# Cross-attention and block-sparse FFN, then grouped cross-attention and clustered FFN

A Trainium2 kernel in Tile, and a series of changes to it. Each change is traced through the code, then its result is given.

The kernel keeps sixteen 128-row token tiles in SBUF as `X` and updates them through two layers. Layer 0 runs attention per pair of tiles, then an FFN in which `chosen` marks one unit of every 32; the products with `W1` and `W2`, like layer 1's projections, use a seven-product scheme in `winograd`, with operand sums made on GpSimd by `four_sums`. Layer 1 walks 32 units of token group `T` and head group `g`, keeps the weight sums of the first group in DRAM tiles for later groups, and ends in a cluster-gated dense step whose first twelve results wait in `YD`. TensorE writes PSUM banks, VectorE and ScalarE empty them, and DMAs go out from SP. Tile orders the engines from the accesses to each tile, and a tile of a full tag waits until an earlier tile's accessors have finished.

## The inputs

The reference program's inputs, by name, type and shape:

~~~text
x: float32 [32, 64, 512]
ctx_4096: float32 [32, 64, 512]
mask_1x1xSxS2_ff0: float32 [1, 1, 64, 64]
L0_xattn_Wq_w: float32 [512, 512]
L0_xattn_Wq_b: float32 [512]
L0_xattn_Wk_w: float32 [512, 512]
L0_xattn_Wk_b: float32 [512]
L0_xattn_fn_w: float32 [512]
L0_xattn_qn_w: float32 [512]
L0_xattn_kn_w: float32 [512]
L0_ffn_c1_w: float32 [16, 512]
L0_ffn_c2_w: float32 [1792, 16]
L0_ffn_w1: float32 [1792, 512]
L0_ffn_w2t: float32 [1792, 512]
L1_xattn_Wq: float32 [4096, 512]
L1_xattn_Wk: float32 [1024, 512]
L1_xattn_Wv: float32 [1024, 512]
L1_xattn_Wo: float32 [512, 4096]
L1_xattn_q_norm_w: float32 [128]
L1_xattn_k_norm_w: float32 [128]
L1_ffn_weight: float32 [512, 512]
L1_ffn_bias: float32 [512]
L1_ffn_centroids: float32 [64, 512]
L1_ffn_assignments: int32 [512]
~~~

## The kernel

This version passes the check below.

~~~python
from contextlib import ExitStack
import concourse.bass as bass
import concourse.tile as tile
from concourse import mybir
from concourse.masks import make_identity
from concourse._compat import with_exitstack
F32 = mybir.dt.float32
I32 = mybir.dt.int32
AF = mybir.ActivationFunctionType
ALU = mybir.AluOpType
AX = mybir.AxisListType
PSUM = bass.MemoryType.PSUM
P = 128
B = 32
S = 64
D = 512
C = D // P
NT = B * S // P
INTER = 1792
QW = 448
BLK = 32
NBQ = QW // BLK
HC = INTER // 2 // P
RANK = 16
G = 8
J = 4
HD = 128
NCL = 64
@with_exitstack
def tile_kernel(
    ctx: ExitStack,
    tc: tile.TileContext,
    x: bass.AP,
    cnat: bass.AP,
    cT: bass.AP,
    mask: bass.AP,
    wq0: bass.AP,
    wk0: bass.AP,
    bq0: bass.AP,
    bk0: bass.AP,
    fnw: bass.AP,
    cols: bass.AP,
    c1: bass.AP,
    c2: bass.AP,
    w1: bass.AP,
    w2: bass.AP,
    wq1: bass.AP,
    wkv1: bass.AP,
    wo1: bass.AP,
    wd: bass.AP,
    cent: bass.AP,
    bd: bass.AP,
    assign: bass.AP,
    out: bass.AP,
):
    nc = tc.nc
    const = ctx.enter_context(tc.tile_pool(name="const", bufs=1))
    small = ctx.enter_context(tc.tile_pool(name="small", bufs=4))
    xpool = ctx.enter_context(tc.tile_pool(name="xpool", bufs=1))
    ident = const.tile([P, P], F32, name="ident")
    make_identity(nc, ident)
    ones = const.tile([P, 1], F32, name="ones")
    nc.vector.memset(ones, 1.0)
    eps5 = const.tile([P, 1], F32, name="eps5")
    nc.vector.memset(eps5, 1e-5)
    eps6 = const.tile([P, 1], F32, name="eps6")
    nc.vector.memset(eps6, 1e-6)
    down = const.tile([P, BLK], F32, name="down")
    nc.gpsimd.iota(
        down, pattern=[[-1, BLK]], base=BLK, channel_multiplier=0,
        allow_small_or_imprecise_dtypes=True,
    )
    XG = [xpool.tile([P, 4, D], F32, name=f"x_{i}", tag=f"x_{i}") for i in range(4)]
    X = [XG[t // 4][:, t % 4, :] for t in range(NT)]
    dram = ctx.enter_context(tc.tile_pool(name="dram", bufs=1, space=bass.MemoryType.DRAM))
    def ln_stats(mv, t):
        st = small.tile([P, 6], F32, name="st", tag="st")
        nc.vector.bn_stats(st, X[t])
        nc.vector.bn_aggr(mv, st)
    def ln_apply(xn, t, mean, rstd):
        nc.vector.tensor_scalar(xn, X[t], mean, rstd, ALU.subtract, ALU.mult)
    def layernorm(xn, t):
        mv = small.tile([P, 2], F32, name="mv", tag="mv")
        ln_stats(mv, t)
        rs = small.tile([P, 1], F32, name="rs", tag="rs")
        nc.scalar.activation(rs, mv[:, 1:2], AF.Sqrt, bias=eps5)
        nc.vector.reciprocal(rs, rs)
        ln_apply(xn, t, mv[:, 0:1], rs)
    def four_sums(eng, s, w11, w12, w21, w22, right, steps=(0, 1, 2, 3)):
        if right:
            pairs = ((w12, w11), (w22, s[0]), (w22, w12), (w21, s[1]))
        else:
            pairs = ((w21, w22), (s[0], w11), (w11, w21), (w12, s[1]))
        for k in steps:
            op = ALU.add if k == 0 and not right else ALU.subtract
            ins = eng.tensor_tensor(s[k], *pairs[k], op)
        return ins.ins
    ORDER = (1, 5, 6, 2, 7, 3, 4)
    UNUSED = {False: 2, True: 1}
    LEFT = {1: 0, 2: 1, 3: 7, 4: 3, 5: 4, 6: 5, 7: 6}
    RIGHT = {1: 0, 2: 2, 3: 3, 4: 7, 5: 4, 6: 5, 7: 6}
    def winograd(bank, mm, keep, put):
        b1 = bank()
        mm(1, b1, True)
        e1 = keep(0, b1)
        b2 = bank()
        mm(5, b2, True)
        e5 = keep(1, b2)
        mm(6, b1, False)
        u2 = keep(2, b1)
        b3 = bank()
        mm(2, b3, True)
        put(0, 0, b3, e1)
        mm(7, b1, False)
        put(1, 1, b1, e5)
        mm(3, b2, False)
        put(0, 1, b2, u2)
        mm(4, b1, False)
        put(1, 0, b1, None)
    def q_quarter(g, k):
        return wq1[g][:, 2 * (k % 2) : 2 * (k % 2) + 2, 256 * (k // 2) : 256 * (k // 2) + 256]
    def kv_quarter(p, k):
        return wkv1[2 * p + k % 2][:, 2 * (k // 2) : 2 * (k // 2) + 2, :]
    def o_quarter(g, k):
        return wo1[g][:, 2 * (k // 2) : 2 * (k // 2) + 2, 256 * (k % 2) : 256 * (k % 2) + 256]
    def kept(name, n):
        return [
            [dram.tile([P, 2, 256], F32, name=f"{name}_{g}_{k}", tag=f"{name}_{g}_{k}") for k in range(4)]
            for g in range(n)
        ]
    WQS, WKS, WOS = kept("wqs", G), kept("wks", G // 2), kept("wos", G)
    def transposed(ps, src):
        for c in range(C):
            nc.tensor.transpose(ps[:, c, :], src[:, c * P : (c + 1) * P], ident)
    with ExitStack() as l0:
        w1pool = l0.enter_context(tc.tile_pool(name="ffnw1", bufs=1, side="right"))
        C1R = w1pool.tile([P, C, 4, 32], F32, name="C1R")
        C2R = w1pool.tile([P, QW], F32, name="C2R")
        nc.vector.memset(C1R, 0.0)
        def place(n):
            return w1pool.tile([P, 2, QW], F32, name=n, tag=n)
        W1 = [[place(f"w1_{u}_{k}") for k in range(4)] for u in range(2)]
        for u in range(2):
            s = [place(f"w1s_{u}_{k}") for k in range(3)]
            W1[u] += [s[0], s[1], W1[u][UNUSED[True]], s[2]]
        with ExitStack() as pa:
            wpool = pa.enter_context(tc.tile_pool(name="l0w", bufs=1))
            wk = pa.enter_context(tc.tile_pool(name="l0work", bufs=2))
            ps_t = pa.enter_context(tc.tile_pool(name="ps_t", bufs=3, space=PSUM))
            ps_m = pa.enter_context(tc.tile_pool(name="ps_m", bufs=3, space=PSUM))
            ps_s = pa.enter_context(tc.tile_pool(name="ps_s", bufs=2, space=PSUM))
            WQ = wpool.tile([P, C, D], F32, name="WQ")
            WK = wpool.tile([P, C, D], F32, name="WK")
            bq = wpool.tile([P, D], F32, name="bq")
            bk = wpool.tile([P, D], F32, name="bk")
            fnb = wpool.tile([P, D], F32, name="fnb")
            colt = const.tile([P, 14], F32, name="colt")
            wqk = wpool.tile([P, C], F32, name="wqk")
            bmask = wpool.tile([P, P], F32, name="bmask")
            nc.vector.memset(bmask, 0.0)
            nc.vector.memset(bmask[0:S, S:P], -1e30)
            nc.vector.memset(bmask[S:P, 0:S], -1e30)
            def rows_of(i, ap):
                return ap[2 * i * P : (2 * i + 2) * P, :].rearrange("(a p) d -> p a d", p=P)
            def load_tokens(i):
                nc.sync.dma_start(XG[i // 2][:, 2 * (i % 2) : 2 * (i % 2) + 2, :], rows_of(i, x))
            def load_context(i):
                cn = wk.tile([P, 2, D], F32, name=f"cn_{i}", tag="cn", bufs=4)
                nc.sync.dma_start(cn, rows_of(i, cnat))
                return cn
            def load_turned(i):
                ct = wk.tile([P, C, 2 * P], F32, name=f"ct_{i}", tag="ct", bufs=2)
                nc.sync.dma_start(ct, cT[i // 2][:, :, 2 * P * (i % 2) : 2 * P * (i % 2 + 1)])
                return ct
            def norm(i, cn):
                mv = small.tile([P, 2, 2], F32, name="mv2", tag="mv2")
                ss = small.tile([P, 2], F32, name="ss", tag="ss")
                for tt in range(2):
                    ln_stats(mv[:, tt, :], 2 * i + tt)
                    scr = wk.tile([P, D], F32, name="scr", tag="scr", bufs=1)
                    nc.scalar.activation(scr, cn[:, tt, :], AF.Square, accum_out=ss[:, tt : tt + 1])
                rs = small.tile([P, 4], F32, name="rs4", tag="rs4")
                nc.scalar.activation(rs[:, 0:2], mv[:, :, 1], AF.Sqrt, bias=eps5)
                nc.scalar.activation(rs[:, 2:4], ss, AF.Sqrt, bias=eps6, scale=1.0 / D)
                nc.vector.reciprocal(rs, rs)
                xn = wk.tile([P, 2, D], F32, name="xn", tag="xn")
                for tt in range(2):
                    ln_apply(xn[:, tt, :], 2 * i + tt, mv[:, tt, 0:1], rs[:, tt : tt + 1])
                return xn, rs
            def project(i, ct, xn, rs):
                kb = wk.tile([P, 2, D], F32, name=f"kb_{i}", tag="kb")
                qT = wk.tile([P, 2, C, P], F32, name=f"qT_{i}", tag="qT")
                sq = small.tile([P, 4], F32, name="sq4", tag="sq4")
                xT = wk.tile([P, 2, C, P], F32, name="xT", tag="xT")
                qb = wk.tile([P, 2, D], F32, name="qb", tag="qb", bufs=1)
                for tt in range(2):
                    pk = ps_m.tile([P, D], F32, name="pk", tag="pm")
                    for c in range(C):
                        nc.tensor.matmul(
                            pk, ct[:, c, tt * P : (tt + 1) * P], WK[:, c, :], start=c == 0, stop=c == C - 1
                        )
                    nc.vector.scalar_tensor_tensor(
                        kb[:, tt, :], pk, rs[:, 2 + tt : 3 + tt], bk, ALU.mult, ALU.add
                    )
                    scr = wk.tile([P, D], F32, name="scr", tag="scr", bufs=1)
                    nc.scalar.activation(scr, kb[:, tt, :], AF.Square, accum_out=sq[:, 2 + tt : 3 + tt])
                for tt in range(2):
                    pt = ps_t.tile([P, C, P], F32, name="pt", tag="pt")
                    transposed(pt, xn[:, tt, :])
                    nc.scalar.copy(xT[:, tt], pt)
                for tt in range(2):
                    pq = ps_m.tile([P, D], F32, name="pq", tag="pm")
                    for c in range(C):
                        nc.tensor.matmul(pq, xT[:, tt, c, :], WQ[:, c, :], start=c == 0, stop=c == C - 1)
                    nc.vector.tensor_add(qb[:, tt, :], pq, bq)
                    scr = wk.tile([P, D], F32, name="scr", tag="scr", bufs=1)
                    nc.scalar.activation(scr, qb[:, tt, :], AF.Square, accum_out=sq[:, tt : tt + 1])
                for tt in range(2):
                    pt = ps_t.tile([P, C, P], F32, name="ptq", tag="pt")
                    transposed(pt, qb[:, tt, :])
                    nc.scalar.copy(qT[:, tt], pt)
                nc.scalar.activation(sq, sq, AF.Sqrt, bias=eps6, scale=1.0 / D)
                nc.vector.reciprocal(sq, sq)
                return kb, qT, sq
            def attend0(i, cn, rs, kb, qT, sq):
                psc = ps_s.tile([P, 2, P], F32, name="psc", tag="psc")
                s1 = wk.tile([P, 2, P], F32, name="s1", tag="s1")
                for tt in range(2):
                    nc.vector.tensor_scalar(
                        kb[:, tt, :], kb[:, tt, :], sq[:, 2 + tt : 3 + tt], None, ALU.mult
                    )
                    pt = ps_t.tile([P, C, P], F32, name="ptk", tag="pt")
                    transposed(pt, kb[:, tt, :])
                    kT = wk.tile([P, C, P], F32, name="kT", tag="kT")
                    nc.vector.tensor_mul(kT, pt, wqk[:, :, None].to_broadcast([P, C, P]))
                    for c in range(C):
                        nc.tensor.matmul(
                            psc[:, tt, :], qT[:, tt, c, :], kT[:, c, :], start=c == 0, stop=c == C - 1
                        )
                    nc.vector.scalar_tensor_tensor(
                        s1[:, tt, :], psc[:, tt, :], sq[:, tt : tt + 1], bmask, ALU.mult, ALU.add
                    )
                    nc.vector.scalar_tensor_tensor(
                        cn[:, tt, :], cn[:, tt, :], rs[:, 2 + tt : 3 + tt], fnb, ALU.mult, ALU.mult
                    )
                nm = small.tile([P, 2], F32, name="nm", tag="nm")
                nc.vector.tensor_reduce(nm, s1, AX.X, ALU.max, negate=True)
                sm = small.tile([P, 2], F32, name="sm", tag="sm")
                for tt in range(2):
                    nc.scalar.activation(
                        s1[:, tt, :], s1[:, tt, :], AF.Exp,
                        bias=nm[:, tt : tt + 1], accum_out=sm[:, tt : tt + 1],
                    )
                nc.vector.reciprocal(sm, sm)
                pa_t = ps_t.tile([P, 2, P], F32, name="pa_t", tag="pt")
                for tt in range(2):
                    nc.tensor.transpose(pa_t[:, tt, :], s1[:, tt, :], ident)
                aT = wk.tile([P, 2, P], F32, name="aT", tag="aT")
                nc.scalar.copy(aT, pa_t)
                return sm, aT
            def add_values(i, cn, sm, aT):
                for tt in range(2):
                    po = ps_m.tile([P, D], F32, name="po", tag="pm")
                    nc.tensor.matmul(po, aT[:, tt, :], cn[:, tt, :], start=True, stop=True)
                    xt = X[2 * i + tt]
                    nc.vector.scalar_tensor_tensor(xt, po, sm[:, tt : tt + 1], xt, ALU.mult, ALU.add)
            load_tokens(0)
            ct = {0: load_turned(0)}
            for c in range(C):
                nc.sync.dma_start(WK[:, c, :], wk0[:, c, :])
                if c == 0:
                    nc.sync.dma_start(colt, cols)
            cn = {0: load_context(0)}
            for c in range(C):
                nc.sync.dma_start(WQ[:, c, :], wq0[:, c, :])
            nc.sync.dma_start(bk, bk0.to_broadcast([P, D]))
            nc.sync.dma_start(bq, bq0.to_broadcast([P, D]))
            load_tokens(1)
            ct[1], cn[1] = load_turned(1), load_context(1)
            nc.sync.dma_start(fnb, fnw.to_broadcast([P, D]))
            for c in range(C):
                nc.vector.tensor_scalar(WK[:, c, :], WK[:, c, :], colt[:, c : c + 1], None, ALU.mult)
            nc.vector.tensor_mul(wqk, colt[:, C : 2 * C], colt[:, 2 * C : 3 * C])
            nc.vector.tensor_scalar(wqk, wqk, float(D) ** -0.5, None, ALU.mult)
            NP = NT // 2
            ready = norm(0, cn[0])
            held = {}
            for i in range(NP + 2):
                if i + 2 < NP:
                    load_tokens(i + 2)
                    ct[i + 2], cn[i + 2] = load_turned(i + 2), load_context(i + 2)
                if i == 1:
                    for q in range(4):
                        nc.sync.dma_start(C1R[:, :, q, 0:RANK], c1)
                        nc.sync.dma_start(C2R[32 * q : 32 * q + RANK, :], c2[:, q * QW : (q + 1) * QW])
                if 1 <= i < 5:
                    u, kk = (i - 1) // 2, (i - 1) % 2
                    for n in range(2):
                        nc.sync.dma_start(
                            W1[u][2 * kk + n],
                            w1[:, 2 * kk : 2 * kk + 2, (2 * u + n) * QW : (2 * u + n + 1) * QW],
                        )
                if i in (4, 6):
                    w = W1[(i - 4) // 2]
                    four_sums(nc.gpsimd, w[4:], *w[:4], True)
                if i < NP:
                    xn, rs = ready
                    done = project(i, ct.pop(i), xn, rs)
                    held[i] = (rs, *done)
                if i + 1 < NP:
                    ready = norm(i + 1, cn[i + 1])
                if 2 <= i:
                    add_values(i - 2, cn.pop(i - 2), *held.pop(i - 2))
                if 1 <= i <= NP:
                    held[i - 1] = attend0(i - 1, cn[i - 1], *held[i - 1])
        with ExitStack() as pb:
            wk = pb.enter_context(tc.tile_pool(name="ffnwork", bufs=2, reuse_waits="tile"))
            gpool = pb.enter_context(tc.tile_pool(name="ffng", bufs=1, reuse_waits="tile"))
            w2pool = pb.enter_context(
                tc.tile_pool(name="ffnw2", bufs=1, side="right", reuse_waits="tile")
            )
            ps_p = pb.enter_context(tc.tile_pool(name="ps_p", bufs=4, space=PSUM, reuse_waits="tile"))
            ps_t = pb.enter_context(tc.tile_pool(name="ps_t1", bufs=2, space=PSUM, reuse_waits="tile"))
            ps_i = pb.enter_context(tc.tile_pool(name="ps_i", bufs=1, space=PSUM, reuse_waits="tile"))
            W2 = [w2pool.tile([P, HC, 256], F32, name=f"w2_{k}", tag=f"w2_{k}") for k in range(4)]
            for k in (0, 1, 3, 2):
                nc.sync.dma_start(
                    W2[k], w2[:, (k // 2) * HC : (k // 2 + 1) * HC, (k % 2) * 256 : (k % 2) * 256 + 256]
                )
            s = [w2pool.tile([P, HC, 256], F32, name=f"w2s_{k}", tag=f"w2s_{k}") for k in range(3)]
            W2 += [s[0], s[1], W2[UNUSED[True]], s[2]]
            down_b = down[:, None, :].to_broadcast([P, 2 * NBQ, BLK])
            def prep(p):
                xT = wk.tile([P, C, 2 * P], F32, name=f"xT2_{p}", tag="xT2")
                for m in range(2):
                    xn = wk.tile([P, D], F32, name="xn2", tag="xn2")
                    layernorm(xn, 2 * p + m)
                    pt = ps_t.tile([P, C, P], F32, name="pt2", tag="pt")
                    transposed(pt, xn)
                    nc.scalar.copy(xT[:, :, m * P : (m + 1) * P], pt)
                pz = ps_t.tile([P, 2 * P], F32, name="pz", tag="pt")
                for c in range(C):
                    nc.tensor.matmul(
                        pz, C1R[:, c].rearrange("p q r -> p (q r)"), xT[:, c, :],
                        start=c == 0, stop=c == C - 1,
                    )
                z = wk.tile([P, 2 * P], F32, name="z", tag="z", bufs=1)
                nc.scalar.copy(z, pz)
                return xT, z
            def sums(xT):
                q = [xT[:, 2 * k : 2 * k + 2, m * P : (m + 1) * P] for m in range(2) for k in range(2)]
                s = [wk.tile([P, 2, P], F32, name=f"xs{k}", tag=f"xs{k}") for k in range(3)]
                q += [s[0], s[1], q[UNUSED[False]], s[2]]
                four_sums(nc.gpsimd, q[4:], *q[:4], False)
                return q
            def chosen(z, u, m):
                pi = ps_i.tile([P, 2, 512], F32, name="pi", tag="pi")
                for n in range(2):
                    rows = slice(32 * (2 * u + n), 32 * (2 * u + n) + RANK)
                    with tc.high_priority(offset=100) if n == 1 else ExitStack():
                        nc.tensor.matmul(
                            pi[:, n, 0:QW], z[rows, m * P : (m + 1) * P], C2R[rows, :],
                            start=True, stop=True,
                        )
                pi = pi[:, :, 0:QW].rearrange("p n (a b) -> p n a b", b=BLK)
                mx = small.tile([P, 2, 2 * NBQ], F32, name="m", tag="m", bufs=2)
                nc.vector.tensor_reduce(mx[:, 0].rearrange("p (n a) -> p n a", n=2), pi, AX.X, ALU.max)
                e = wk.tile([P, 2 * NBQ, BLK], F32, name="e", tag="e", bufs=3)
                nc.vector.tensor_tensor(
                    e.rearrange("p (n a) b -> p n a b", n=2), pi,
                    mx[:, 0].rearrange("p (n a) -> p n a", n=2)[:, :, :, None].to_broadcast(
                        [P, 2, NBQ, BLK]
                    ),
                    ALU.is_equal,
                )
                turned = nc.gpsimd.tensor_tensor(e, e, down_b, ALU.mult)
                nc.vector.tensor_reduce(mx[:, 1], e, AX.X, ALU.max)
                nc.vector.tensor_tensor(
                    e, e, mx[:, 1, :, None].to_broadcast([P, 2 * NBQ, BLK]), ALU.is_equal
                )
                return e.rearrange("p (n a) b -> p n (a b)", n=2), turned
            def front(xq, e, u):
                g = [gpool.tile([P, 2, QW], F32, name="g", tag="g", bufs=3) for m in range(2)]
                def mm(i, ps, first):
                    for c in range(2):
                        nc.tensor.matmul(
                            ps, xq[LEFT[i]][:, c, :], W1[u][RIGHT[i]][:, c, :],
                            start=first and c == 0, stop=c == 1, skip_group_check=True,
                        )
                def keep(n, ps):
                    h = wk.tile([P, QW], F32, name=f"hk{n}", tag="hk", bufs=3)
                    nc.scalar.copy(h, ps)
                    return h
                def put(m, n, ps, kept):
                    if (m, n) == (1, 1):
                        ps = keep(3, ps)
                    if kept is not None:
                        nc.vector.tensor_add(kept, ps, kept)
                        ps = kept
                    nc.vector.scalar_tensor_tensor(g[m][:, n, :], ps, 0.0, e[m][:, n], ALU.max, ALU.mult)
                winograd(lambda: ps_p.tile([P, QW], F32, name="ph", tag="pp"), mm, keep, put)
                return [t.rearrange("p n c -> p (n c)") for t in g]
            def turn(g, gq, u):
                for m in range(2):
                    gT = gpool.tile([P, HC, P], F32, name="gT", tag=f"gT{m}{u}")
                    for a, n in ((0, 4), (4, HC - 4)):
                        pt = ps_t.tile([P, n, P], F32, name="ptg", tag="pt")
                        for k in range(n):
                            nc.tensor.transpose(pt[:, k, :], g[m][:, (a + k) * P : (a + k + 1) * P], ident)
                        nc.scalar.copy(gT[:, a : a + n, :], pt)
                    gq[2 * m + u] = gT
            def back(p, gq, between=None):
                s = [gpool.tile([P, HC, P], F32, name=f"gs{k}", tag=f"gs{k}") for k in range(3)]
                q = gq + [s[0], s[1], gq[UNUSED[False]], s[2]]
                four_sums(nc.gpsimd, q[4:], *gq, False)
                def mm(i, ps, first):
                    for c in range(HC):
                        nc.tensor.matmul(
                            ps, q[LEFT[i]][:, c, :], W2[RIGHT[i]][:, c, :],
                            start=first and c == 0, stop=c == HC - 1, skip_group_check=True,
                        )
                    if i == ORDER[1] and between is not None:
                        between()
                def add(m, n, ps):
                    xq = X[2 * p + m][:, 256 * n : 256 * n + 256]
                    nc.vector.tensor_add(xq, xq, ps)
                def keep(n, ps):
                    add(*((0, 0), (1, 1), (0, 1))[n], ps)
                winograd(
                    lambda: ps_p.tile([P, 256], F32, name="po", tag="pp"), mm, keep,
                    lambda m, n, ps, kept: add(m, n, ps),
                )
            NP = NT // 2
            xT, z = prep(0)
            e, first = zip(*(chosen(z, 0, m) for m in range(2)))
            xq = sums(xT)
            last = None
            for p in range(NP):
                if last is not None:
                    turn(last[1], last[0], 1)
                g = front(xq, e, 0)
                e = [chosen(z, 1, 0)]
                if last is None:
                    e.append(chosen(z, 1, 1))
                    for steps, ins in (((0, 1), first[1]), ((2, 3), e[1][1])):
                        with tc.issue_after(ins.ins):
                            four_sums(nc.gpsimd, W2[4:], *W2[:4], True, steps)
                else:
                    back(p - 1, last[0], lambda: e.append(chosen(z, 1, 1)))
                if p + 1 < NP:
                    xT, z = prep(p + 1)
                gq = [None] * 4
                turn(g, gq, 0)
                e_now = [t[0] for t in e]
                if p + 1 < NP:
                    e = [chosen(z, 0, m)[0] for m in range(2)]
                g = front(xq, e_now, 1)
                if p + 1 < NP:
                    xq = sums(xT)
                last = (gq, g)
            turn(last[1], last[0], 1)
            back(NP - 1, last[0])
    with ExitStack() as pc:
        weights = ExitStack()
        wst = weights.enter_context(tc.tile_pool(name="l1w", bufs=1, side="right", reuse_waits="tile"))
        cpool = pc.enter_context(tc.tile_pool(name="l1ctx", bufs=1, reuse_waits="tile"))
        lpool = pc.enter_context(tc.tile_pool(name="l1ffn", bufs=1, reuse_waits="tile"))
        wk = pc.enter_context(tc.tile_pool(name="l1work", bufs=2, reuse_waits="tile"))
        ps_j = pc.enter_context(tc.tile_pool(name="ps_j", bufs=3, space=PSUM, reuse_waits="tile"))
        ps_c = pc.enter_context(tc.tile_pool(name="ps_c", bufs=1, space=PSUM, reuse_waits="tile"))
        ps_v = pc.enter_context(tc.tile_pool(name="ps_v", bufs=1, space=PSUM, reuse_waits="tile"))
        ps_1 = pc.enter_context(tc.tile_pool(name="ps_1", bufs=2, space=PSUM, reuse_waits="tile"))
        msk = wk.tile([P, S], F32, name="msk", bufs=1)
        nc.sync.dma_start(msk[0:S, :], mask)
        nc.sync.dma_start(msk[S:P, :], mask)
        msk_b = msk[:, None, :].to_broadcast([P, 8, S])
        wkc = wk.tile([P, 1], F32, name="wkc", bufs=1)
        nc.vector.tensor_mul(wkc, colt[:, 12:13], colt[:, 13:14])
        nc.vector.tensor_scalar(wkc, wkc, float(HD) ** -0.5, None, ALU.mult)
        ones32 = wk.tile([P, 32], F32, name="ones32", bufs=1)
        nc.vector.memset(ones32, 1.0)
        WD = lpool.tile([P, C, D], F32, name="WD")
        CE = lpool.tile([P, C, NCL], F32, name="CE")
        bdb = lpool.tile([P, D], F32, name="bdb")
        hits = lpool.tile([P, NCL], F32, name="hits")
        nc.vector.memset(hits, 0.0)
        asg = lpool.tile([NCL, D], F32, name="asg")
        asg_i = lpool.tile([NCL, D], I32, name="asg_i")
        row = lpool.tile([NCL, 1], F32, name="row")
        nc.gpsimd.iota(
            row, pattern=[[0, 1]], base=0, channel_multiplier=1, allow_small_or_imprecise_dtypes=True
        )
        YD = [dram.tile([P, D], F32, name=f"yd_{t}", tag=f"yd_{t}") for t in range(12)]
        first_sums = []
        def load_weights(w_in, sums, n, T, right, tag, bufs):
            use = RIGHT if right else LEFT
            out = {
                i: wst.tile([P, 2, 256], F32, name=f"{tag}_{n}_{i}", tag=tag, bufs=bufs) for i in ORDER
            }
            by = {use[i]: w for i, w in out.items()}
            by[UNUSED[right]] = by[6]
            if T == 0:
                for k in (1, 0, 3, 2) if right else (2, 3, 0, 1):
                    nc.sync.dma_start(by[k], w_in(n, k))
                s = [by[k] for k in range(4, 8)]
                with tc.issue_after(first_sums[0]) if tag == "wo" else ExitStack():
                    four_sums(nc.gpsimd, s, *(by[k] for k in range(4)), right)
            else:
                for i in ORDER:
                    k = use[i]
                    nc.sync.dma_start(out[i], w_in(n, k) if k < 4 else sums[n][k - 4])
            return out
        def keep_sum(out, i, sums, n, right, last):
            k = (RIGHT if right else LEFT)[i] - 4
            if k >= 0:
                ins = nc.sync.dma_start(sums[n][k], out[i])
                tc.add_manual_dep(
                    ins.ins, last.ins.name,
                    mybir.DependencyInfo(mybir.DependencyClass.Sync, mybir.DependencyReason.DATA),
                    reason="stored after its use",
                )
        def bank():
            return ps_j.tile([P, 2, 256], F32, name="b", tag="pj")
        def products(out, lhs, rhs, first):
            for h in range(2):
                for c in range(2):
                    last = nc.tensor.matmul(
                        out[:, h, :], lhs(h, c), rhs(h, c),
                        start=first and h == 0 and c == 0, stop=c == 1, skip_group_check=True,
                    )
            return last
        def sbuf_keep(n, ps):
            e = wk.tile([P, 2, 256], F32, name=f"keep{n}", tag="keep", bufs=4)
            nc.scalar.copy(e, ps)
            return e
        def tokens(T):
            xt = cpool.tile([P, C, 512], F32, name=f"xt_{T}", tag="xt")
            for a in range(4):
                xn = cpool.tile([P, D], F32, name="xn1", tag="xn1", bufs=2)
                layernorm(xn, 4 * T + a)
                pt = ps_1.tile([P, C, P], F32, name="ptx", tag="p1")
                transposed(pt, xn)
                nc.scalar.copy(xt[:, :, a * P : (a + 1) * P], pt)
            q = [xt[:, 2 * i : 2 * i + 2, 256 * j : 256 * j + 256] for i in range(2) for j in range(2)]
            s = [cpool.tile([P, 2, 256], F32, name=f"tx_{T}_{k}", tag=f"tx_{k}") for k in range(4)]
            first_sums.append(four_sums(nc.gpsimd, s, *q, True))
            return q + s
        def context(T):
            ct = cpool.tile([P, C, 512], F32, name=f"ct_{T}", tag="ct")
            nc.sync.dma_start(ct, cT[T])
            v = ct.rearrange("p (h c) (t a k) -> p a h c t k", h=2, a=2, k=P)
            q = [v[:, a, h].rearrange("p c t k -> p t c k") for a in range(2) for h in range(2)]
            s = [cpool.tile([P, 2, 2, P], F32, name=f"sc_{T}_{k}", tag=f"sc_{k}") for k in range(4)]
            four_sums(nc.gpsimd, s, *q, False)
            return q + s
        def project_kv(cts, gp, T):
            w = load_weights(kv_quarter, WKS, gp, T, True, "wkv", 6)
            kv = [wk.tile([P, 4, 2 * HD], F32, name=f"kv{k}", tag="kv", bufs=3) for k in range(2)]
            def mm(i, ps, first):
                last = products(ps, lambda h, c: cts[LEFT[i]][:, h, c, :], lambda h, c: w[i][:, c, :], first)
                if T == 0:
                    keep_sum(w, i, WKS, gp, True, last)
            def put(a, k, ps, kept):
                o = kv[k].rearrange("p (t a) c -> p a t c", a=2)[:, a]
                if kept is None:
                    nc.scalar.copy(o, ps)
                else:
                    nc.vector.tensor_add(o, ps, kept)
            winograd(bank, mm, sbuf_keep, put)
            return kv
        def project_q(xts, g, T):
            w = load_weights(q_quarter, WQS, g, T, False, "wq", 7)
            qT = wk.tile([P, 8, J, S], F32, name="qT1", tag="qT1", bufs=1)
            qsq = wk.tile([P, 8, J, S], F32, name="qsq", tag="qsq", bufs=1)
            def mm(i, ps, first):
                last = products(
                    ps, lambda h, c: w[i][:, c, h * HD : (h + 1) * HD],
                    lambda h, c: xts[RIGHT[i]][:, c, :], first,
                )
                if T == 0:
                    keep_sum(w, i, WQS, g, False, last)
            def quarter(t, hh, th):
                return t[:, 4 * th : 4 * th + 4, 2 * hh : 2 * hh + 2, :].rearrange("p b j t -> p j b t")
            def put(hh, th, ps, kept):
                o = quarter(qT, hh, th)
                ps = ps.rearrange("p j (b t) -> p j b t", t=S)
                if kept is None:
                    nc.scalar.copy(o, ps)
                else:
                    nc.vector.tensor_add(o, ps, kept.rearrange("p j (b t) -> p j b t", t=S))
                o = qT[:, 4 * th : 4 * th + 4, 2 * hh : 2 * hh + 2, :]
                nc.scalar.activation(
                    qsq[:, 4 * th : 4 * th + 4, 2 * hh : 2 * hh + 2, :], o, AF.Square
                )
            winograd(bank, mm, sbuf_keep, put)
            return qT, qsq
        def norms(kv, qsq):
            ksq = wk.tile([P, 4, HD], F32, name="ksq", tag="ksq", bufs=1)
            nc.scalar.activation(ksq, kv[:, :, 0:HD], AF.Square)
            ss = small.tile([P, 20], F32, name="ss20", tag="ss20")
            nc.vector.tensor_reduce(ss[:, 0:4], ksq, AX.X, ALU.add)
            pr = ps_1.tile([P, 512], F32, name="pr", tag="p1")
            for r in range(4):
                nc.tensor.matmul(
                    pr[32 * r : 32 * r + 32, :], ones32,
                    qsq[:, 2 * r : 2 * r + 2].rearrange("p b j t -> p (b j t)"),
                    start=True, stop=True,
                )
            rt = wk.tile([P, 512], F32, name="rt", tag="rt", bufs=1)
            nc.scalar.activation(ss[:, 0:4], ss[:, 0:4], AF.Sqrt, bias=eps5, scale=1.0 / HD)
            nc.scalar.activation(rt, pr, AF.Sqrt, bias=eps5, scale=1.0 / HD)
            pt = ps_1.tile([P, 4, P], F32, name="prt", tag="p1")
            for k in range(4):
                nc.tensor.transpose(pt[:, k, :], rt[:, k * P : (k + 1) * P], ident)
            nc.vector.reciprocal(ss[:, 0:4], ss[:, 0:4])
            nc.vector.reciprocal(
                ss[:, 4:20].rearrange("p (r k b) -> p b k r", k=2, b=2),
                pt.rearrange("p (b k) (r x) -> p b k r x", k=2, x=32)[:, :, :, :, 0],
            )
            return ss
        def keys(kv, ss):
            kn = wk.tile([P, 4, HD], F32, name="kn", tag="ksq", bufs=1)
            nc.vector.tensor_mul(
                kn, kv[:, :, 0:HD], ss[:, 0:4, None].to_broadcast([P, 4, HD])
            )
            pt = ps_1.tile([P, 4, P], F32, name="ptk1", tag="p1")
            for a in range(4):
                nc.tensor.transpose(pt[:, a, :], kn[:, a, :], ident)
            kT = wk.tile([P, 512], F32, name="kT1", tag="kT1")
            nc.vector.tensor_scalar(kT, pt.rearrange("p a t -> p (a t)"), wkc, None, ALU.mult)
            return kT
        def softmax(h, qT, kT, ss):
            sc = ps_c.tile([P, 8, S], F32, name="sc", tag="sc")
            for a in range(2):
                for pp in range(2):
                    for b in range(2):
                        bb = 2 * (2 * h + a) + b
                        nc.tensor.matmul(
                            sc[:, 4 * a + 2 * pp + b, :],
                            qT[:, bb, 2 * pp : 2 * pp + 2, :].rearrange("p h t -> p (h t)"),
                            kT[:, bb * S : (bb + 1) * S], start=True, stop=True,
                        )
            pr = wk.tile([P, 8, S], F32, name="prob", tag="prob", bufs=3)
            r = ss[:, 4 + 8 * h : 12 + 8 * h, None].to_broadcast([P, 8, S])
            nc.vector.tensor_mul(pr, sc, r)
            nc.gpsimd.tensor_tensor(pr, pr, msk_b, ALU.add)
            mx = small.tile([P, 2, 8], F32, name="mx", tag="mx")
            nc.vector.tensor_reduce(mx[:, 0, :], pr, AX.X, ALU.max)
            nc.gpsimd.tensor_tensor(
                pr, pr, mx[:, 0, :, None].to_broadcast([P, 8, S]), ALU.subtract
            )
            nc.scalar.activation(pr, pr, AF.Exp)
            nc.vector.tensor_reduce(mx[:, 1, :], pr, AX.X, ALU.add)
            nc.vector.reciprocal(mx[:, 1, :], mx[:, 1, :])
            nc.gpsimd.tensor_tensor(
                pr, pr, mx[:, 1, :, None].to_broadcast([P, 8, S]), ALU.mult
            )
            return pr
        def attend(oT, h, kv, pr):
            pt = ps_1.tile([P, 2, 2, P], F32, name="pta", tag="p1")
            for a in range(2):
                for pp in range(2):
                    k = 4 * a + 2 * pp
                    nc.tensor.transpose(
                        pt[:, a, pp, :], pr[:, k : k + 2, :].rearrange("p b s -> p (b s)"), ident
                    )
            aT = wk.tile([P, 2, 2 * P], F32, name="aT1", tag="aT1", bufs=1)
            nc.scalar.copy(aT, pt.rearrange("p a b t -> p a (b t)"))
            pv = ps_v.tile([P, 2, 2, 2 * P], F32, name="pv", tag="pv")
            for a in range(2):
                for b in range(2):
                    rows = slice(b * S, (b + 1) * S)
                    nc.tensor.matmul(
                        pv[:, b, a, :], kv[rows, 2 * h + a, HD : 2 * HD], aT[rows, a, :],
                        start=True, stop=True,
                    )
            for b, eng in ((0, nc.vector.tensor_copy), (1, nc.scalar.copy)):
                o = oT[:, 2 * h : 2 * h + 2, :, b * S : (b + 1) * S]
                eng(o, pv[:, b].rearrange("p a (j t) -> p a j t", t=S))
        def out_sums(oT):
            v = oT.rearrange("p (t a) (h c) k -> p a h t c k", a=2, h=2)
            q = [v[:, a, h] for a in range(2) for h in range(2)]
            s = [wk.tile([P, 2, 2, P], F32, name=f"so{k}", tag=f"so{k}", bufs=1) for k in range(4)]
            four_sums(nc.gpsimd, s, *q, False)
            return q + s
        def project_out(ots, g, T):
            w = load_weights(o_quarter, WOS, g, T, True, "wo", 7)
            xq = XG[T].rearrange("p (t a) (h c) -> p a h t c", a=2, h=2)
            def mm(i, ps, first):
                last = products(ps, lambda h, c: ots[LEFT[i]][:, h, c, :], lambda h, c: w[i][:, c, :], first)
                if T == 0:
                    keep_sum(w, i, WOS, g, True, last)
            def add(i, j, ps):
                nc.vector.tensor_add(xq[:, i, j], xq[:, i, j], ps)
            def keep(n, ps):
                add(*((0, 0), (1, 1), (0, 1))[n], ps)
            winograd(bank, mm, keep, lambda i, j, ps, kept: add(i, j, ps))
        def clusters(t, xT):
            xn = cpool.tile([P, D], F32, name="xn1", tag="xn1", bufs=2)
            layernorm(xn, t)
            pt = ps_1.tile([P, C, P], F32, name="pt4", tag="p1")
            transposed(pt, xn)
            nc.scalar.copy(xT, pt)
            pl = ps_1.tile([P, NCL], F32, name="pl", tag="p1")
            for c in range(C):
                nc.tensor.matmul(pl, xT[:, c, :], CE[:, c, :], start=c == 0, stop=c == C - 1)
            nm = small.tile([P, 3], F32, name="nm4", tag="nm4")
            nc.vector.tensor_reduce(nm[:, 0:1], pl, AX.X, ALU.max)
            nc.vector.tensor_scalar(nm[:, 0:1], nm[:, 0:1], -10.0, None, ALU.mult)
            e = small.tile([P, NCL], F32, name="e4", tag="e4", bufs=2)
            nc.scalar.activation(e, pl, AF.Exp, bias=nm[:, 0:1], scale=10.0, accum_out=nm[:, 1:2])
            nc.vector.reciprocal(nm[:, 1:2], nm[:, 1:2])
            nc.vector.tensor_scalar(e, e, nm[:, 1:2], 0.01, ALU.mult, ALU.is_gt)
            nc.vector.tensor_max(hits, hits, e)
            nc.vector.tensor_reduce(nm[:, 2:3], e, AX.X, ALU.max)
            return nm[:, 2:3]
        def dense(t, xT, hit, y):
            pd = ps_j.tile([P, D], F32, name="pd", tag="pj")
            for c in range(C):
                nc.tensor.matmul(pd, xT[:, c, :], WD[:, c, :], start=c == 0, stop=c == C - 1)
            nc.vector.tensor_add(y, pd, bdb)
            nc.vector.scalar_tensor_tensor(y, y, hit, X[t], ALU.mult, ALU.add)
        units = [(T, g) for T in range(4) for g in range(G)]
        with tc.high_priority(offset=300):
            cts = context(0)
        kvs = project_kv(cts, 0, 0)
        xts = tokens(0)
        nc.sync.dma_start(WD, wd)
        nc.sync.dma_start(CE, cent)
        nc.sync.dma_start(bdb, bd.to_broadcast([P, D]))
        nc.sync.dma_start(asg_i, assign.to_broadcast([NCL, D]))
        nc.vector.tensor_copy(asg, asg_i)
        nc.vector.tensor_scalar(asg, asg, row, None, ALU.is_equal)
        qT, qsq = project_q(xts, 0, 0)
        ss = norms(kvs[0], qsq)
        kT = keys(kvs[0], ss)
        last = None
        for n, (T, g) in enumerate(units):
            kv = kvs[g % 2]
            probs = [softmax(h, qT, kT, ss) for h in range(2)]
            if last is not None:
                project_out(*last)
            oT = wk.tile([P, 4, J, P], F32, name="oT", tag="oT")
            for h in range(2):
                attend(oT, h, kv, probs[h])
            last = (out_sums(oT), g, T)
            if T > 0 and 1 <= g <= 4:
                t = 4 * (T - 1) + g - 1
                xT = wk.tile([P, C, P], F32, name="xT4", tag="xT4", bufs=1)
                hit = clusters(t, xT)
                y = cpool.tile([P, D], F32, name="y", tag="xn1", bufs=2)
                dense(t, xT, hit, y)
                nc.sync.dma_start(YD[t], y)
            if n + 1 < len(units):
                T2, g2 = units[n + 1]
                if g2 == 0:
                    xts, cts = tokens(T2), context(T2)
                if g2 % 2 == 0:
                    kvs = project_kv(cts, g2 // 2, T2)
                qT, qsq = project_q(xts, g2, T2)
                ss = norms(kvs[g2 % 2], qsq)
                kT = keys(kvs[g2 % 2], ss)
        project_out(*last)
        weights.close()
        ypool = pc.enter_context(tc.tile_pool(name="ypool", bufs=1, side="right", reuse_waits="tile"))
        Y = [ypool.tile([P, D], F32, name=f"y_{t}", tag=f"y_{t}") for t in range(NT)]
        for t in range(12):
            nc.sync.dma_start(Y[t], YD[t])
        last = []
        for t in range(12, NT):
            xT = ypool.tile([P, C, P], F32, name=f"xT4_{t}", tag=f"xT4_{t}")
            last.append((t, xT, clusters(t, xT), Y[t]))
        pn = ps_1.tile([NCL, 1], F32, name="pn", tag="p1")
        nc.tensor.matmul(pn, hits, ones, start=True, stop=True)
        csel = small.tile([NCL, 1], F32, name="csel", tag="csel")
        nc.vector.tensor_scalar(csel, pn, 0.5, None, ALU.is_gt)
        cselb = small.tile([NCL, P], F32, name="cselb", tag="cselb", bufs=1)
        nc.vector.tensor_copy(cselb, csel.to_broadcast([NCL, P]))
        prs = ps_1.tile([P, D], F32, name="prs", tag="p1")
        nc.tensor.matmul(prs, cselb, asg, start=True, stop=True)
        rsel = wk.tile([P, D], F32, name="rsel", tag="xT4", bufs=1)
        nc.scalar.copy(rsel, prs)
        for args in last:
            dense(*args)
        for t in range(NT):
            nc.vector.copy_predicated(X[t], rsel.bitcast(I32), Y[t])
            nc.sync.dma_start(out[t * P : (t + 1) * P, :], X[t])
def kernel(**inputs):
    import numpy as np
    import concourse.bacc as bacc
    from concourse.bass_utils import run_bass_kernel_spmd
    a = {k: np.asarray(v) for k, v in inputs.items()}
    def rows(w):
        return w.T.reshape(-1, P, w.shape[0]).transpose(1, 0, 2)
    def by_chunk(v):
        return v.reshape(-1, P).T
    xf = a["x"].reshape(B * S, D)
    ctx = a["ctx_4096"].reshape(B * S, D)
    kv = np.concatenate(
        [a["L1_xattn_Wk"].reshape(G, HD, D), a["L1_xattn_Wv"].reshape(G, HD, D)], axis=1
    )
    laid = {
        "x": xf,
        "cnat": ctx,
        "cT": ctx.reshape(4, 512, C, P).transpose(0, 3, 2, 1),
        "mask": a["mask_1x1xSxS2_ff0"].reshape(S, S),
        "wq0": rows(a["L0_xattn_Wq_w"]),
        "wk0": rows(a["L0_xattn_Wk_w"]),
        "bq0": a["L0_xattn_Wq_b"].reshape(1, D),
        "bk0": a["L0_xattn_Wk_b"].reshape(1, D),
        "fnw": a["L0_xattn_fn_w"].reshape(1, D),
        "cols": np.concatenate(
            [by_chunk(a[k]) for k in (
                "L0_xattn_fn_w", "L0_xattn_qn_w", "L0_xattn_kn_w",
                "L1_xattn_q_norm_w", "L1_xattn_k_norm_w",
            )],
            axis=1,
        ),
        "c1": rows(a["L0_ffn_c1_w"]),
        "c2": a["L0_ffn_c2_w"].T,
        "w1": rows(a["L0_ffn_w1"]),
        "w2": a["L0_ffn_w2t"].reshape(2 * HC, P, D).transpose(1, 0, 2),
        "wq1": a["L1_xattn_Wq"].reshape(G, J * HD, C, P).transpose(0, 3, 2, 1),
        "wkv1": kv.reshape(G, 2 * HD, C, P).transpose(0, 3, 2, 1),
        "wo1": a["L1_xattn_Wo"].reshape(D, G, J, HD).transpose(1, 3, 2, 0),
        "wd": rows(a["L1_ffn_weight"]),
        "cent": rows(a["L1_ffn_centroids"]),
        "bd": a["L1_ffn_bias"].reshape(1, D),
        "assign": a["L1_ffn_assignments"].reshape(1, D),
    }
    nc = bacc.Bacc("TRN2", target_bir_lowering=False, num_devices=1)
    arrays, args = {}, []
    for name, v in laid.items():
        v = np.ascontiguousarray(v)
        arrays[f"in_{name}"] = v
        args.append(
            nc.dram_tensor(f"in_{name}", v.shape, mybir.dt.from_np(v.dtype), kind="ExternalInput").ap()
        )
    args.append(nc.dram_tensor("out_0", (B * S, D), F32, kind="ExternalOutput").ap())
    with tile.TileContext(nc) as tc:
        tile_kernel(tc, *args)
    r = run_bass_kernel_spmd(nc, [arrays], core_ids=[0])
    return r.results[0]["out_0"].reshape(B, S, D)
~~~

## The check

Each version is built for the chip and then run in the instruction-level simulator with its race detector on. The run must end, and the outputs must be finite and agree with the reference within bounds. A version can fail by a data race (a PSUM bank conflict among them), a semaphore race, a deadlock, NaN or inf, wrong values, a read of memory that it has not written, or a refusal by the build. The simulator fills memory that was never written with NaN and refuses most reads of bytes that still belong to an earlier tile. Tile gives a tile its slot at its first write; tiles of one tag take their slots in the order in which the code first writes them, while other ready work may be reordered; a deadlock over slots is found when the kernel is built.

## Change 1, to the kernel above

~~~diff
--- before.py
+++ after.py
@@ -353,32 +353,36 @@
                 q += [s[0], s[1], q[UNUSED[False]], s[2]]
                 four_sums(nc.gpsimd, q[4:], *q[:4], False)
                 return q
-            def chosen(z, u, m):
-                pi = ps_i.tile([P, 2, 512], F32, name="pi", tag="pi")
-                for n in range(2):
-                    rows = slice(32 * (2 * u + n), 32 * (2 * u + n) + RANK)
-                    with tc.high_priority(offset=100) if n == 1 else ExitStack():
+            def chosen(z, u):
+                es = []
+                for m in range(2):
+                    pi = ps_i.tile([P, 2, 512], F32, name="pi", tag="pi")
+                    for n in range(2):
+                        rows = slice(32 * (2 * u + n), 32 * (2 * u + n) + RANK)
                         nc.tensor.matmul(
                             pi[:, n, 0:QW], z[rows, m * P : (m + 1) * P], C2R[rows, :],
                             start=True, stop=True,
                         )
-                pi = pi[:, :, 0:QW].rearrange("p n (a b) -> p n a b", b=BLK)
-                mx = small.tile([P, 2, 2 * NBQ], F32, name="m", tag="m", bufs=2)
-                nc.vector.tensor_reduce(mx[:, 0].rearrange("p (n a) -> p n a", n=2), pi, AX.X, ALU.max)
-                e = wk.tile([P, 2 * NBQ, BLK], F32, name="e", tag="e", bufs=3)
-                nc.vector.tensor_tensor(
-                    e.rearrange("p (n a) b -> p n a b", n=2), pi,
-                    mx[:, 0].rearrange("p (n a) -> p n a", n=2)[:, :, :, None].to_broadcast(
-                        [P, 2, NBQ, BLK]
-                    ),
-                    ALU.is_equal,
-                )
-                turned = nc.gpsimd.tensor_tensor(e, e, down_b, ALU.mult)
-                nc.vector.tensor_reduce(mx[:, 1], e, AX.X, ALU.max)
-                nc.vector.tensor_tensor(
-                    e, e, mx[:, 1, :, None].to_broadcast([P, 2 * NBQ, BLK]), ALU.is_equal
-                )
-                return e.rearrange("p (n a) b -> p n (a b)", n=2), turned
+                    pi = pi[:, :, 0:QW].rearrange("p n (a b) -> p n a b", b=BLK)
+                    mx = small.tile([P, 2, 2 * NBQ], F32, name="m", tag="m", bufs=2)
+                    nc.vector.tensor_reduce(
+                        mx[:, 0].rearrange("p (n a) -> p n a", n=2), pi, AX.X, ALU.max
+                    )
+                    e = wk.tile([P, 2 * NBQ, BLK], F32, name="e", tag="e", bufs=3)
+                    nc.vector.tensor_tensor(
+                        e.rearrange("p (n a) b -> p n a b", n=2), pi,
+                        mx[:, 0].rearrange("p (n a) -> p n a", n=2)[:, :, :, None].to_broadcast(
+                            [P, 2, NBQ, BLK]
+                        ),
+                        ALU.is_equal,
+                    )
+                    turned = nc.gpsimd.tensor_tensor(e, e, down_b, ALU.mult)
+                    nc.vector.tensor_reduce(mx[:, 1], e, AX.X, ALU.max)
+                    nc.vector.tensor_tensor(
+                        e, e, mx[:, 1, :, None].to_broadcast([P, 2 * NBQ, BLK]), ALU.is_equal
+                    )
+                    es.append(e.rearrange("p (n a) b -> p n (a b)", n=2))
+                return es, turned
             def front(xq, e, u):
                 g = [gpool.tile([P, 2, QW], F32, name="g", tag="g", bufs=3) for m in range(2)]
                 def mm(i, ps, first):
@@ -409,7 +413,7 @@
                             nc.tensor.transpose(pt[:, k, :], g[m][:, (a + k) * P : (a + k + 1) * P], ident)
                         nc.scalar.copy(gT[:, a : a + n, :], pt)
                     gq[2 * m + u] = gT
-            def back(p, gq, between=None):
+            def back(p, gq):
                 s = [gpool.tile([P, HC, P], F32, name=f"gs{k}", tag=f"gs{k}") for k in range(3)]
                 q = gq + [s[0], s[1], gq[UNUSED[False]], s[2]]
                 four_sums(nc.gpsimd, q[4:], *gq, False)
@@ -419,8 +423,6 @@
                             ps, q[LEFT[i]][:, c, :], W2[RIGHT[i]][:, c, :],
                             start=first and c == 0, stop=c == HC - 1, skip_group_check=True,
                         )
-                    if i == ORDER[1] and between is not None:
-                        between()
                 def add(m, n, ps):
                     xq = X[2 * p + m][:, 256 * n : 256 * n + 256]
                     nc.vector.tensor_add(xq, xq, ps)
@@ -432,28 +434,27 @@
                 )
             NP = NT // 2
             xT, z = prep(0)
-            e, first = zip(*(chosen(z, 0, m) for m in range(2)))
+            e, first = chosen(z, 0)
             xq = sums(xT)
             last = None
             for p in range(NP):
                 if last is not None:
                     turn(last[1], last[0], 1)
                 g = front(xq, e, 0)
-                e = [chosen(z, 1, 0)]
-                if last is None:
-                    e.append(chosen(z, 1, 1))
-                    for steps, ins in (((0, 1), first[1]), ((2, 3), e[1][1])):
+                e, after = chosen(z, 1)
+                if p == 0:
+                    for steps, ins in (((0, 1), first), ((2, 3), after)):
                         with tc.issue_after(ins.ins):
                             four_sums(nc.gpsimd, W2[4:], *W2[:4], True, steps)
-                else:
-                    back(p - 1, last[0], lambda: e.append(chosen(z, 1, 1)))
                 if p + 1 < NP:
                     xT, z = prep(p + 1)
+                if last is not None:
+                    back(p - 1, last[0])
                 gq = [None] * 4
                 turn(g, gq, 0)
-                e_now = [t[0] for t in e]
+                e_now = e
                 if p + 1 < NP:
-                    e = [chosen(z, 0, m)[0] for m in range(2)]
+                    e, _ = chosen(z, 0)
                 g = front(xq, e_now, 1)
                 if p + 1 < NP:
                     xq = sums(xT)
~~~

The change makes `chosen` handle both token tiles in one call at default priority, drops the `between` callback, and moves `back(p - 1, ...)` behind `prep(p + 1)`. Two things are to be checked: whether the three slots of tag `e` can serve every mask in first-write order without a cyclic wait, and whether `back(p - 1, ...)` still reads its own `gT` tiles before `turn(g, gq, 0)` rewrites those slots.

Tag `e` has `bufs=3`. For one pair the first writes are e0, e1 in `chosen(z, 0)` and e2, e3 in `chosen(z, 1)`; the next pair's e4, e5 follow, ahead of `front(xq, e_now, 1)`. e3 and e4 take the slots that `front(xq, e, 0)` released. e5 needs the slot of e2 or e3, whose last readers are puts of `front(xq, e_now, 1)`. Those puts use `ps_p` banks, `hk` and `g` slots and finished masks, never e5, its `m` tile or the `ps_i` slot. They run while e5 waits, so no circle forms.

Each tag `gT{m}{u}` has one slot. At the top of trip `p`, `turn(last[1], last[0], 1)` completes the four tiles of pair `p - 1`. `back(p - 1, last[0])` reads all four and stands before `turn(g, gq, 0)`, so the new `gT` writes wait for its sums and matmuls.

Crossing `prep(p + 1)` is harmless: it reads `X[2p+2]` and `X[2p+3]`, while `back` writes `X[2p-2]` and `X[2p-1]`. Both tiles' matmuls on `z` precede its rewrite.

Verdict: it passes the check.

Result: the version passed the check.

## Change 2, to the kernel above

~~~diff
--- before.py
+++ after.py
@@ -744,13 +744,6 @@
             for h in range(2):
                 attend(oT, h, kv, probs[h])
             last = (out_sums(oT), g, T)
-            if T > 0 and 1 <= g <= 4:
-                t = 4 * (T - 1) + g - 1
-                xT = wk.tile([P, C, P], F32, name="xT4", tag="xT4", bufs=1)
-                hit = clusters(t, xT)
-                y = cpool.tile([P, D], F32, name="y", tag="xn1", bufs=2)
-                dense(t, xT, hit, y)
-                nc.sync.dma_start(YD[t], y)
             if n + 1 < len(units):
                 T2, g2 = units[n + 1]
                 if g2 == 0:
~~~

The change removes from the unit loop the block that runs `clusters` and `dense` on an earlier group's token tiles and stores `y` to `YD[t]`. Two things are to be checked: whether every `YD[t]` has been written by the time it is loaded into `Y[t]`, and whether `hits` covers all sixteen token tiles when the `pn` matmul reads it.

`YD` holds twelve DRAM tiles of 128 by 512. The only line that wrote them was `nc.sync.dma_start(YD[t], y)`, with `t = 4 * (T - 1) + g - 1`, which gave 0 to 11 over `T` 1 to 3 and `g` 1 to 4. That line is removed, and no remaining line has `YD` as a destination. After the unit loop, `for t in range(12):` still issues `nc.sync.dma_start(Y[t], YD[t])`. The load of `YD[0]` has no writer to wait for and reads memory that was never written, which the simulator holds as NaN. The run breaks on that tile. A chip would load whatever bytes were there, and `copy_predicated` would move them into `X[0]` wherever `rsel` is nonzero.

`hits` is raised only by `nc.vector.tensor_max(hits, hits, e)` in `clusters`. Its one remaining caller is `for t in range(12, NT):`, so the `pn` matmul sees 4 of 16 tiles, 512 of 2048 rows. This second fault leaves finite values and stops nothing; only a comparison of the output could show it, so the unwritten tile is met first.

Verdict: it produces NaN or inf.

Result: the version produced NaN or inf.

~~~text
NonfiniteError: yd_0_3545 has 65536 nan elements, 100%
~~~

## Change 3, on top of change 1

~~~diff
--- before.py
+++ after.py
@@ -93,8 +93,7 @@
             pairs = ((w21, w22), (s[0], w11), (w11, w21), (w12, s[1]))
         for k in steps:
             op = ALU.add if k == 0 and not right else ALU.subtract
-            ins = eng.tensor_tensor(s[k], *pairs[k], op)
-        return ins.ins
+            eng.tensor_tensor(s[k], *pairs[k], op)
     ORDER = (1, 5, 6, 2, 7, 3, 4)
     UNUSED = {False: 2, True: 1}
     LEFT = {1: 0, 2: 1, 3: 7, 4: 3, 5: 4, 6: 5, 7: 6}
@@ -492,7 +491,6 @@
             row, pattern=[[0, 1]], base=0, channel_multiplier=1, allow_small_or_imprecise_dtypes=True
         )
         YD = [dram.tile([P, D], F32, name=f"yd_{t}", tag=f"yd_{t}") for t in range(12)]
-        first_sums = []
         def load_weights(w_in, sums, n, T, right, tag, bufs):
             use = RIGHT if right else LEFT
             out = {
@@ -503,33 +501,23 @@
             if T == 0:
                 for k in (1, 0, 3, 2) if right else (2, 3, 0, 1):
                     nc.sync.dma_start(by[k], w_in(n, k))
-                s = [by[k] for k in range(4, 8)]
-                with tc.issue_after(first_sums[0]) if tag == "wo" else ExitStack():
-                    four_sums(nc.gpsimd, s, *(by[k] for k in range(4)), right)
+                four_sums(nc.gpsimd, [by[k] for k in range(4, 8)], *(by[k] for k in range(4)), right)
+                for k in range(4):
+                    nc.sync.dma_start(sums[n][k], by[4 + k])
             else:
                 for i in ORDER:
                     k = use[i]
                     nc.sync.dma_start(out[i], w_in(n, k) if k < 4 else sums[n][k - 4])
             return out
-        def keep_sum(out, i, sums, n, right, last):
-            k = (RIGHT if right else LEFT)[i] - 4
-            if k >= 0:
-                ins = nc.sync.dma_start(sums[n][k], out[i])
-                tc.add_manual_dep(
-                    ins.ins, last.ins.name,
-                    mybir.DependencyInfo(mybir.DependencyClass.Sync, mybir.DependencyReason.DATA),
-                    reason="stored after its use",
-                )
         def bank():
             return ps_j.tile([P, 2, 256], F32, name="b", tag="pj")
         def products(out, lhs, rhs, first):
             for h in range(2):
                 for c in range(2):
-                    last = nc.tensor.matmul(
+                    nc.tensor.matmul(
                         out[:, h, :], lhs(h, c), rhs(h, c),
                         start=first and h == 0 and c == 0, stop=c == 1, skip_group_check=True,
                     )
-            return last
         def sbuf_keep(n, ps):
             e = wk.tile([P, 2, 256], F32, name=f"keep{n}", tag="keep", bufs=4)
             nc.scalar.copy(e, ps)
@@ -544,7 +532,7 @@
                 nc.scalar.copy(xt[:, :, a * P : (a + 1) * P], pt)
             q = [xt[:, 2 * i : 2 * i + 2, 256 * j : 256 * j + 256] for i in range(2) for j in range(2)]
             s = [cpool.tile([P, 2, 256], F32, name=f"tx_{T}_{k}", tag=f"tx_{k}") for k in range(4)]
-            first_sums.append(four_sums(nc.gpsimd, s, *q, True))
+            four_sums(nc.gpsimd, s, *q, True)
             return q + s
         def context(T):
             ct = cpool.tile([P, C, 512], F32, name=f"ct_{T}", tag="ct")
@@ -558,9 +546,7 @@
             w = load_weights(kv_quarter, WKS, gp, T, True, "wkv", 6)
             kv = [wk.tile([P, 4, 2 * HD], F32, name=f"kv{k}", tag="kv", bufs=3) for k in range(2)]
             def mm(i, ps, first):
-                last = products(ps, lambda h, c: cts[LEFT[i]][:, h, c, :], lambda h, c: w[i][:, c, :], first)
-                if T == 0:
-                    keep_sum(w, i, WKS, gp, True, last)
+                products(ps, lambda h, c: cts[LEFT[i]][:, h, c, :], lambda h, c: w[i][:, c, :], first)
             def put(a, k, ps, kept):
                 o = kv[k].rearrange("p (t a) c -> p a t c", a=2)[:, a]
                 if kept is None:
@@ -574,12 +560,10 @@
             qT = wk.tile([P, 8, J, S], F32, name="qT1", tag="qT1", bufs=1)
             qsq = wk.tile([P, 8, J, S], F32, name="qsq", tag="qsq", bufs=1)
             def mm(i, ps, first):
-                last = products(
+                products(
                     ps, lambda h, c: w[i][:, c, h * HD : (h + 1) * HD],
                     lambda h, c: xts[RIGHT[i]][:, c, :], first,
                 )
-                if T == 0:
-                    keep_sum(w, i, WQS, g, False, last)
             def quarter(t, hh, th):
                 return t[:, 4 * th : 4 * th + 4, 2 * hh : 2 * hh + 2, :].rearrange("p b j t -> p j b t")
             def put(hh, th, ps, kept):
@@ -688,9 +672,7 @@
             w = load_weights(o_quarter, WOS, g, T, True, "wo", 7)
             xq = XG[T].rearrange("p (t a) (h c) -> p a h t c", a=2, h=2)
             def mm(i, ps, first):
-                last = products(ps, lambda h, c: ots[LEFT[i]][:, h, c, :], lambda h, c: w[i][:, c, :], first)
-                if T == 0:
-                    keep_sum(w, i, WOS, g, True, last)
+                products(ps, lambda h, c: ots[LEFT[i]][:, h, c, :], lambda h, c: w[i][:, c, :], first)
             def add(i, j, ps):
                 nc.vector.tensor_add(xq[:, i, j], xq[:, i, j], ps)
             def keep(n, ps):
@@ -722,9 +704,8 @@
             nc.vector.tensor_add(y, pd, bdb)
             nc.vector.scalar_tensor_tensor(y, y, hit, X[t], ALU.mult, ALU.add)
         units = [(T, g) for T in range(4) for g in range(G)]
-        with tc.high_priority(offset=300):
+        with tc.high_priority(offset=400):
             cts = context(0)
-        kvs = project_kv(cts, 0, 0)
         xts = tokens(0)
         nc.sync.dma_start(WD, wd)
         nc.sync.dma_start(CE, cent)
@@ -732,6 +713,7 @@
         nc.sync.dma_start(asg_i, assign.to_broadcast([NCL, D]))
         nc.vector.tensor_copy(asg, asg_i)
         nc.vector.tensor_scalar(asg, asg, row, None, ALU.is_equal)
+        kvs = project_kv(cts, 0, 0)
         qT, qsq = project_q(xts, 0, 0)
         ss = norms(kvs[0], qsq)
         kT = keys(kvs[0], ss)
~~~

The change stores the weight sums to DRAM inside `load_weights` instead of through `keep_sum`, drops the `first_sums` ordering, and moves the first `project_kv` behind `tokens(0)`. Two things are to be checked: whether the seventh `wkv` tile can get one of six slots without its sum or store blocking the release it awaits, and whether `WQS`, `WKS` and `WOS` receive finished sums before later groups load them.

For `wkv` the first writes run in this order: loads into `by[1]`, `by[0]`, `by[3]`, `by[2]`, then sums into `by[4]` and `by[5]`. That fills six slots. The third sum goes to `by[6]`, the same tile as `by[1]`, after the first sum has read it. The fourth, `by[7]`, is `out[4]`, the seventh tile. `by[0]` is `out[1]`: its readers are the first sum and the products of `mm(1, b1, True)`. Neither touches `by[7]`, and `by[0]` is not stored. Its slot comes free, `by[7]` is written, and its store follows. `mm(4, b1, False)` is the last product, so nothing that frees the slot waits for it.

Each `nc.sync.dma_start(sums[n][k], by[4 + k])` reads a tile that `four_sums` wrote, so it waits for that sum; slot reuse waits for the store. At `T == 0` every `n` is stored: 4 for `WKS`, 8 each for `WQS` and `WOS`. Loads come at `T > 0`, later in the code, from the same DRAM tiles, so each waits for its store's completion. The dropped return values have no remaining user.

Verdict: it passes the check.

Result: the version passed the check.

## Change 4, on top of change 3

~~~diff
--- before.py
+++ after.py
@@ -362,26 +362,23 @@
                             pi[:, n, 0:QW], z[rows, m * P : (m + 1) * P], C2R[rows, :],
                             start=True, stop=True,
                         )
-                    pi = pi[:, :, 0:QW].rearrange("p n (a b) -> p n a b", b=BLK)
-                    mx = small.tile([P, 2, 2 * NBQ], F32, name="m", tag="m", bufs=2)
-                    nc.vector.tensor_reduce(
-                        mx[:, 0].rearrange("p (n a) -> p n a", n=2), pi, AX.X, ALU.max
-                    )
-                    e = wk.tile([P, 2 * NBQ, BLK], F32, name="e", tag="e", bufs=3)
-                    nc.vector.tensor_tensor(
-                        e.rearrange("p (n a) b -> p n a b", n=2), pi,
-                        mx[:, 0].rearrange("p (n a) -> p n a", n=2)[:, :, :, None].to_broadcast(
-                            [P, 2, NBQ, BLK]
-                        ),
-                        ALU.is_equal,
-                    )
-                    turned = nc.gpsimd.tensor_tensor(e, e, down_b, ALU.mult)
-                    nc.vector.tensor_reduce(mx[:, 1], e, AX.X, ALU.max)
-                    nc.vector.tensor_tensor(
-                        e, e, mx[:, 1, :, None].to_broadcast([P, 2 * NBQ, BLK]), ALU.is_equal
-                    )
-                    es.append(e.rearrange("p (n a) b -> p n (a b)", n=2))
-                return es, turned
+                pi = pi[:, :, 0:QW].rearrange("p n (a b) -> p n a b", b=BLK)
+                mx = small.tile([P, 2, 2 * NBQ], F32, name="m", tag="m", bufs=2)
+                nc.vector.tensor_reduce(mx[:, 0].rearrange("p (n a) -> p n a", n=2), pi, AX.X, ALU.max)
+                e = wk.tile([P, 2 * NBQ, BLK], F32, name="e", tag="e", bufs=3)
+                nc.vector.tensor_tensor(
+                    e.rearrange("p (n a) b -> p n a b", n=2), pi,
+                    mx[:, 0].rearrange("p (n a) -> p n a", n=2)[:, :, :, None].to_broadcast(
+                        [P, 2, NBQ, BLK]
+                    ),
+                    ALU.is_equal,
+                )
+                turned = nc.gpsimd.tensor_tensor(e, e, down_b, ALU.mult)
+                nc.vector.tensor_reduce(mx[:, 1], e, AX.X, ALU.max)
+                nc.vector.tensor_tensor(
+                    e, e, mx[:, 1, :, None].to_broadcast([P, 2 * NBQ, BLK]), ALU.is_equal
+                )
+                return e.rearrange("p (n a) b -> p n (a b)", n=2), turned
             def front(xq, e, u):
                 g = [gpool.tile([P, 2, QW], F32, name="g", tag="g", bufs=3) for m in range(2)]
                 def mm(i, ps, first):
@@ -412,7 +409,7 @@
                             nc.tensor.transpose(pt[:, k, :], g[m][:, (a + k) * P : (a + k + 1) * P], ident)
                         nc.scalar.copy(gT[:, a : a + n, :], pt)
                     gq[2 * m + u] = gT
-            def back(p, gq):
+            def back(p, gq, between=None):
                 s = [gpool.tile([P, HC, P], F32, name=f"gs{k}", tag=f"gs{k}") for k in range(3)]
                 q = gq + [s[0], s[1], gq[UNUSED[False]], s[2]]
                 four_sums(nc.gpsimd, q[4:], *gq, False)
@@ -422,6 +419,8 @@
                             ps, q[LEFT[i]][:, c, :], W2[RIGHT[i]][:, c, :],
                             start=first and c == 0, stop=c == HC - 1, skip_group_check=True,
                         )
+                    if i == ORDER[1] and between is not None:
+                        between()
                 def add(m, n, ps):
                     xq = X[2 * p + m][:, 256 * n : 256 * n + 256]
                     nc.vector.tensor_add(xq, xq, ps)
~~~

The change moves the mask computation in `chosen` out of the loop over `m`, returns a mask view in place of `es`, and gives `back` an optional `between` callback. Two things are to be checked: whether the single `ps_i` slot passes between the two `pi` tiles with each result used as needed, and whether `chosen` returns a value that `front` can index as `e[m][:, n]` for both token tiles.

Pool `ps_i` has one slot. Inside `for m in range(2):` only the `pi` allocation and its two matmuls remain. The `pi` of `m` 0 has no reader, so its slot is released after its matmuls and passes to the `pi` of `m` 1. The code after the loop reads the second tile only. The slot therefore causes no circular wait, but the first tile's scores are discarded and only one mask is built; `es` stays empty. That is a fault in the values.

`chosen` now returns `e.rearrange("p (n a) b -> p n (a b)", n=2)`, one view of shape 128 by 2 by 448, together with `turned`, and `e, first = chosen(z, 0)` binds the view to `e`. The first `front(xq, e, 0)` reaches `put(0, 0, b3, e1)`. There `e[0]` indexes the partition dimension and leaves 2 by 448, and `[:, 0]` leaves 2 partitions. `g[0][:, 0, :]` has 128 partitions, and so does `ps`. The `scalar_tensor_tensor` in `put` has operands that disagree, and the build refuses it while tracing, before the discarded scores can affect any value.

Verdict: the build refuses it.

Result: the version was refused by the build.

~~~text
AssertionError: scalar_tensor_tensor partition size mismatch: AP[0] has 128 partitions, AP[2] has 2 partitions
  line 441, in tile_kernel: g = front(xq, e, 0)
  line 401, in front: winograd(lambda: ps_p.tile([P, QW], F32, name="ph", tag="pp"), mm, keep, put)
  line 112, in winograd: put(0, 0, b3, e1)
  line 400, in put: nc.vector.scalar_tensor_tensor(g[m][:, n, :], ps, 0.0, e[m][:, n], ALU.max, ALU.mult)
~~~
